# Combining of gathered expert rows: accumulate-DMA into x replaced by plain gathers into a ring in xs_a and pairwise adds on GpSimd

A Trainium2 kernel in raw Bass, reviewed for correctness before it was run.

## The reference

~~~python
import numpy as np
import jax
import jax.numpy as jnp
def _softmax(x, axis=-1):
    return jax.nn.softmax(x, axis=axis)
def _gelu(x):
    return jax.nn.gelu(x, approximate=True)
def _silu(x):
    return jax.nn.silu(x)
def _sigmoid(x):
    return jax.nn.sigmoid(x)
def _layernorm(x, axis=-1, eps=1e-05):
    m = jnp.mean(x, axis=axis, keepdims=True)
    v = jnp.var(x, axis=axis, keepdims=True)
    return (x - m) / jnp.sqrt(v + eps)
def _scatter_add(tgt, idx, src, axis=0):
    return tgt.at[idx].add(src)
def _segment_sum(src, seg, n):
    return jax.ops.segment_sum(src, seg, n)
kernel_name = 'mk_hybrid_d1_jaxref_r8_9f4598'
def setup_inputs(seed: int=0):
    np.random.seed(seed)
    _w = jnp.asarray
    def _L0_attn_a_setup():
        import jax, jax.numpy as jnp
        import numpy as np
        import math
        N_EMBD = 128
        N_HEAD = 16
        HEAD_DIM = N_EMBD // N_HEAD
        BLOCK_SIZE = 256
        ROPE_BASE = 10000.0
        B, T = (4, 256)
        def _rope_cache(n_pos):
            theta = 1.0 / ROPE_BASE ** (jnp.arange(0, HEAD_DIM, 2, dtype=jnp.float32) / HEAD_DIM)
            idx_theta = jnp.arange(n_pos, dtype=jnp.float32)[:, None] * theta[None, :]
            return (jnp.cos(idx_theta), jnp.sin(idx_theta))
        def _apply_rope(x):
            cos, sin = _rope_cache(x.shape[1])
            cos = cos[None, :, None, :]
            sin = sin[None, :, None, :]
            xs = x.reshape(*x.shape[:-1], HEAD_DIM // 2, 2)
            x0, x1 = (xs[..., 0], xs[..., 1])
            out = jnp.stack([x0 * cos - x1 * sin, x1 * cos + x0 * sin], axis=-1)
            return out.reshape(x.shape)
        key = jax.random.key(seed)
        ks = jax.random.split(key, 5)
        x = jax.random.normal(ks[0], (B, T, N_EMBD), dtype=jnp.float32)
        s1 = 1.0 / math.sqrt(N_EMBD)
        W_attn = jax.random.uniform(ks[1], (N_EMBD, 3 * N_EMBD), jnp.float32, -s1, s1)
        b_attn = jax.random.uniform(ks[2], (3 * N_EMBD,), jnp.float32, -s1, s1)
        W_proj = jax.random.uniform(ks[3], (N_EMBD, N_EMBD), jnp.float32, -s1, s1)
        b_proj = jax.random.uniform(ks[4], (N_EMBD,), jnp.float32, -s1, s1)
        return {'x': x, 'W_attn': W_attn, 'b_attn': b_attn, 'W_proj': W_proj, 'b_proj': b_proj}
    _L0_attn_a_in = _L0_attn_a_setup()
    def _L0_attn_b_setup():
        import jax, jax.numpy as jnp
        import numpy as np
        ATT_WIDTH = 64
        def _band_mask(T, width, dtype):
            lower = width // 2
            upper = (width - 1) // 2
            i = jnp.arange(T)[:, None]
            j = jnp.arange(T)[None, :]
            keep = (i - j <= lower) & (j - i <= upper)
            return keep.astype(dtype)
        key = jax.random.key(seed)
        k1, k2, k3, k4 = jax.random.split(key, 4)
        B, T, H, D = (8, 256, 128, 128)
        scale = 1.0 / np.sqrt(H)
        return {'inputs': jax.random.normal(k1, (B, T, H), dtype=jnp.float32), 'WQ': jax.random.normal(k2, (H, D), dtype=jnp.float32) * scale, 'WK': jax.random.normal(k3, (H, D), dtype=jnp.float32) * scale, 'WV': jax.random.normal(k4, (H, D), dtype=jnp.float32) * scale}
    _L0_attn_b_in = _L0_attn_b_setup()
    def _L0_ffn_setup():
        import jax, jax.numpy as jnp
        import numpy as np
        N_HEADS = 4
        key = jax.random.key(seed)
        k1, k2, k3, k4 = jax.random.split(key, 4)
        dmodel, n_experts, expert_size = (128, 64, 128)
        B, S = (4, 256)
        x = jax.random.normal(k1, (B, S, dmodel), dtype=jnp.float32)
        expert_sel = jax.random.normal(k2, (n_experts, dmodel), dtype=jnp.float32) * dmodel ** (-0.5)
        keys = jax.random.normal(k3, (n_experts, dmodel, expert_size), dtype=jnp.float32) * dmodel ** (-0.5)
        values = jax.random.normal(k4, (n_experts, expert_size, dmodel), dtype=jnp.float32) * (n_experts * expert_size) ** (-0.5)
        return {'x': x, 'expert_sel': expert_sel, 'keys': keys, 'values': values}
    _L0_ffn_in = _L0_ffn_setup()
    _d = {'L0_attn_a_x': _L0_attn_a_in['x'], 'L0_attn_a_W_attn': _L0_attn_a_in['W_attn'], 'L0_attn_a_b_attn': _L0_attn_a_in['b_attn'], 'L0_attn_a_W_proj': _L0_attn_a_in['W_proj'], 'L0_attn_a_b_proj': _L0_attn_a_in['b_proj'], 'L0_attn_b_WQ': _L0_attn_b_in['WQ'], 'L0_attn_b_WK': _L0_attn_b_in['WK'], 'L0_attn_b_WV': _L0_attn_b_in['WV'], 'L0_ffn_expert_sel': _L0_ffn_in['expert_sel'], 'L0_ffn_keys': _L0_ffn_in['keys'], 'L0_ffn_values': _L0_ffn_in['values']}
    _x0 = _d['L0_attn_a_x']
    _d['L0_attn_a_x'] = jax.random.normal(jax.random.fold_in(jax.random.key(seed), 1), (8, 512, 128), dtype=_x0.dtype)
    del _x0
    return _d
def reference(L0_attn_a_x, L0_attn_a_W_attn, L0_attn_a_b_attn, L0_attn_a_W_proj, L0_attn_a_b_proj, L0_attn_b_WQ, L0_attn_b_WK, L0_attn_b_WV, L0_ffn_expert_sel, L0_ffn_keys, L0_ffn_values):
    def _L0_attn_a_ref(x, W_attn, b_attn, W_proj, b_proj):
        import jax, jax.numpy as jnp
        import numpy as np
        import math
        N_EMBD = 128
        N_HEAD = 16
        HEAD_DIM = N_EMBD // N_HEAD
        BLOCK_SIZE = 256
        ROPE_BASE = 10000.0
        B, T = (4, 256)
        def _rope_cache(n_pos):
            theta = 1.0 / ROPE_BASE ** (jnp.arange(0, HEAD_DIM, 2, dtype=jnp.float32) / HEAD_DIM)
            idx_theta = jnp.arange(n_pos, dtype=jnp.float32)[:, None] * theta[None, :]
            return (jnp.cos(idx_theta), jnp.sin(idx_theta))
        def _apply_rope(x):
            cos, sin = _rope_cache(x.shape[1])
            cos = cos[None, :, None, :]
            sin = sin[None, :, None, :]
            xs = x.reshape(*x.shape[:-1], HEAD_DIM // 2, 2)
            x0, x1 = (xs[..., 0], xs[..., 1])
            out = jnp.stack([x0 * cos - x1 * sin, x1 * cos + x0 * sin], axis=-1)
            return out.reshape(x.shape)
        Bx, Tx, C = x.shape
        qkv = jnp.einsum('btc,cd->btd', x, W_attn) + b_attn
        q, k, v = jnp.split(qkv, 3, axis=2)
        q = q.reshape(Bx, Tx, N_HEAD, HEAD_DIM).transpose(0, 2, 1, 3)
        k = k.reshape(Bx, Tx, N_HEAD, HEAD_DIM).transpose(0, 2, 1, 3)
        v = v.reshape(Bx, Tx, N_HEAD, HEAD_DIM).transpose(0, 2, 1, 3)
        q = _apply_rope(q)
        k = _apply_rope(k)
        scale = 1.0 / math.sqrt(HEAD_DIM)
        att = jnp.einsum('bhqd,bhkd->bhqk', q, k) * scale
        causal = jnp.tril(jnp.ones((Tx, Tx), dtype=bool))
        att = jnp.where(causal[None, None], att, -jnp.inf)
        att = jax.nn.softmax(att, axis=-1)
        y = jnp.einsum('bhqk,bhkd->bhqd', att, v)
        y = y.transpose(0, 2, 1, 3).reshape(Bx, Tx, C)
        return jnp.einsum('btc,cd->btd', y, W_proj) + b_proj
    def _L0_attn_b_ref(inputs, WQ, WK, WV):
        import jax, jax.numpy as jnp
        import numpy as np
        ATT_WIDTH = 64
        def _band_mask(T, width, dtype):
            lower = width // 2
            upper = (width - 1) // 2
            i = jnp.arange(T)[:, None]
            j = jnp.arange(T)[None, :]
            keep = (i - j <= lower) & (j - i <= upper)
            return keep.astype(dtype)
        B, T, H = inputs.shape
        D = WQ.shape[1]
        scale = jnp.asarray(D, inputs.dtype) ** 0.5
        q = jnp.einsum('bth,hd->btd', inputs, WQ)
        k = jnp.einsum('bth,hd->btd', inputs, WK)
        v = jnp.einsum('bth,hd->btd', inputs, WV)
        score = jnp.einsum('bqd,bkd->bqk', q, k) / scale
        local = _band_mask(T, ATT_WIDTH, score.dtype)
        score = score * local[None, :, :]
        attn = jax.nn.softmax(score, axis=-1)
        return jnp.einsum('bqk,bkd->bqd', attn, v)
    def _L0_ffn_ref(x, expert_sel, keys, values):
        import jax, jax.numpy as jnp
        import numpy as np
        N_HEADS = 4
        B, S, d = x.shape
        n_experts = keys.shape[0]
        xf = x.reshape(-1, d)
        N = xf.shape[0]
        logits = xf @ expert_sel.T
        sel = jax.nn.sigmoid(logits)
        sel_val, sel_idx = jax.lax.top_k(sel, N_HEADS)
        gates = jnp.zeros((N, n_experts), dtype=x.dtype)
        gates = gates.at[jnp.arange(N)[:, None], sel_idx].set(sel_val)
        h = jnp.einsum('nd,kde->nke', xf, keys)
        scores = jax.nn.relu(h) * gates[:, :, None]
        out = jnp.einsum('nke,kev->nv', scores, values)
        return out.reshape(B, S, -1)
    x = L0_attn_a_x
    x = x + _L0_attn_a_ref(_layernorm(x, axis=-1), L0_attn_a_W_attn, L0_attn_a_b_attn, L0_attn_a_W_proj, L0_attn_a_b_proj)
    x = x + _L0_ffn_ref(_layernorm(x, axis=-1), L0_ffn_expert_sel, L0_ffn_keys, L0_ffn_values)
    x = x + _L0_attn_b_ref(_layernorm(x, axis=-1), L0_attn_b_WQ, L0_attn_b_WK, L0_attn_b_WV)
    x = x + _L0_ffn_ref(_layernorm(x, axis=-1), L0_ffn_expert_sel, L0_ffn_keys, L0_ffn_values)
    return x
_drawn_inputs = setup_inputs
def setup_inputs(seed=0):
    import zlib
    import numpy as np
    out = dict(_drawn_inputs(seed))
    spreads = {}
    factors = {}
    for name, (base, spread) in spreads.items():
        noise = np.random.default_rng([zlib.crc32(name.encode()), seed]).standard_normal(out[name].shape)
        drawn = base * np.exp(spread * noise) if base else spread * noise
        out[name] = jnp.asarray(drawn.astype(out[name].dtype))
    for name, factor in factors.items():
        out[name] = (out[name] * factor).astype(out[name].dtype)
    return out
~~~

## The kernel before

This version passed the check below.

Parts that the change does not touch are left out, as marked.

~~~python
from contextlib import ExitStack
from collections import deque
from itertools import count, zip_longest
import concourse.bass as bass
from concourse import mybir
F32 = mybir.dt.float32
BF16 = mybir.dt.bfloat16
I32 = mybir.dt.int32
U32 = mybir.dt.uint32
ALU = mybir.AluOpType
ACT = mybir.ActivationFunctionType
AX = mybir.AxisListType
ENG = mybir.EngineType
P = 128
B, T, C = 8, 512, 128
TT = T // P
NT = B * TT
NH, HD = 16, 8
NP = NH // 2
NE, TOPK = 64, 4
ROWS = B * T * TOPK
HALF = B // 2
PAGES = 128
assert PAGES * P >= ROWS // 2 + NE * (P - 1)
G = 4
U = 6
GROUPS = PAGES // G
STEPS = GROUPS + 2
AHEAD = 5
FILLS = 16
LANES = 4
FLIGHT = 3
PLAIN = tuple((1, b) for b in range(3, B))
PACED_FROM = 5
SHARED = 2
MAGIC = 12582912.0
ROOT_BITS = float(0x5F3759DF)
ROOT_STEPS = 3
EPS = 1e-5
SCALE_A = float(HD) ** -0.5
SCALE_B = float(C) ** -0.5
NEG = -1e30
JOBS = [
    (0, 1, "XT", 2), (0, 4, "Q", 2),
    (1, 0, "MROW1", 0), (1, 2, "K", 2), (1, 4, "RK", -2),
    (2, 1, "Y0", -1), (2, 3, "Y1", -1),
    (3, 0, "Y2", -1), (3, 2, "Y3", -1), (3, 4, "YT", -1),
    (4, 1, "PJ", -1), (4, 4, "TB", -2), (5, 0, "MROW0", 1),
    (5, 1, "V", 1),
    (6, 4, "NT", -1), (7, 1, "LG", -1),
]
SLOT_US = 0.8
FIRST_IT, LAST_IT = -3, B + 2
def there_is(name, b):
    return 0 <= b < B and (name != "TB" or b % HALF == HALF - 1)
def job_numbers():
    n, out = 0, {}
    for it in range(FIRST_IT, LAST_IT + 1):
        for _, _, name, off in JOBS:
# ... lines 60 to 63 left out
BJOBS = [(1, "S01", 0), (3, "S23", 0), (5, "NT", -1), (6, "LG", -1), (7, "P01", 0), (1, "P23", 0), (3, "XT", 1), (5, "O", 0),
         (6, "Q", 1), (7, "K", 1), (1, "RK", -1), (3, "V", 1), (5, "VO", 1), (6, "TB", -1)]
LAST_IT_B = B + 1
WIN = 192
OUTSIDE = T - WIN
PLACES = 14
BESIDE = {(0, 1): {-1: (10,) + 8 * (1,) + 5 * (0,), 0: PLACES * (1,), 1: 2 * (1,) + 12 * (0,)},
# ... lines 71 to 89 left out
QK_UNITS = [(1, ((3, 0),)), (0, ((3, 0),)), (1, ((2, 0), (0, 384))), (0, ((2, 0), (0, 384)))]
MASKED = [(384, 512), (384, 512), (256, 512), (256, 512)]
KQ_UNITS = [(0, ((0, 0),)), (1, ((0, 0),)), (0, ((1, 0), (3, 384))), (1, ((1, 0), (3, 384)))]
PROB_AT = (0, 1024, 512, 1536, 2048)
def group_number(layer, half, s):
    return GROUPS * (2 * layer + half) + s
def uses(n, u):
    return (n - u + U - 1) // U
def transfer_order():
    out = [("scatter", 0, b) for b in range(B)] + [("gather", 0, 0), ("gather", 0, 1)]
    for b in range(-1, LAST_IT_B + 1):
        far, late = b + 3, b - 2
        if b <= 1:
            out.append(("gather", 0, far))
        if 0 <= late < B:
            out.append(("scatter", 1, late))
        if 1 < b < B - 3:
            out.append(("gather", 0, far))
    return out + [("gather", 1, b) for b in range(B)]
def landed_count(kind, layer, b):
    return 16 * TT * TOPK // LANES * (transfer_order().index((kind, layer, b)) + 1)
def early_steps(it, k):
    j = 8 * (it - B) + k - 3
# ... lines 113 to 119 left out
def build(nc, x_d, w_d, bcol_d, wproj_d, bproj_d, trig_row_d, trig_col_d, wqkv_b_d, esel_d, keys_d, values_d, out_d):
    job = job_numbers()
    bjob = bank_numbers()
    with ExitStack() as ctx:
        def sb(name, shape, dt=F32):
            return ctx.enter_context(nc.sbuf_tensor(name, shape, dt))
        def sem(name):
            return ctx.enter_context(nc.semaphore(name))
        qd = nc.dram_tensor("q_parts", [2, NH, 64, T], BF16).ap()
        kd = nc.dram_tensor("k_parts", [2, NH, 64, T], BF16).ap()
        md = nc.dram_tensor("max_rows", [4, 32, T], BF16).ap()
        sorted_d = [nc.dram_tensor(f"sorted_rows{h}", [PAGES * P, C], F32).ap() for h in range(2)]
        result_d = [[nc.dram_tensor(f"result_rows{l}_{h}", [PAGES * P, C], F32).ap() for h in range(2)] for l in range(2)]
# ... lines 133 to 200 left out
        idx8 = sb("idx8", [P, TT, 8], U32)
        idxf = sb("idxf", [P, TT, TOPK])
        best = sb("best_eight", [P, TT, 8])
        oh = sb("one_hot", [P, TT, TOPK, NE], BF16)
        held = sb("rows_held", [P, 2, NE])
        pages = sb("pages_held", [P, 2, NE])
# ... lines 207 to 225 left out
        rpos = sb("rank_pos", [P, TT, NE])
        prods = [v.rearrange("p (t s e) -> p t s e", t=TT, s=TOPK)
                 for v in (ropea[:, :, :].rearrange("p a n -> p (a n)"), ytwo[:, :, :].rearrange("p a n -> p (a n)"))]
        destf = sb("dest_f", [P, TT * TOPK])
        dest = sb("dest", [P, NT * TOPK], I32)
        tile_e = sb("tile_experts", [1, 2 * PAGES], I32)
        ytf = yts[:, :, :, :].rearrange("p b g n -> p (b g) n")
        xs_a = sb("x_scaled", [P, TT * TOPK, C])
        xs_b = vaug[:, :, :, :, :].rearrange("p b t h (a d) -> p b (t h a d)", a=1).rearrange("p b (n c) -> p b n c", c=C)
        probw = ytf[:, 0:4, :].rearrange("p (b a) (r n) -> p b (a r) n", b=2, r=2)
# ... lines 236 to 247 left out
        ps = ctx.enter_context(nc.psum_tensor("ps", [P, 8, 512], F32))
# ... lines 249 to 285 left out
        yrc_done = sem("yrc_done")
        top_seq = sem("top_seq")
        oh_done = sem("oh_done")
        pos_seq = sem("pos_seq")
        prod_done = sem("prod_done")
        dest_seq = sem("dest_seq")
        landed = [sem(f"landed{i}") for i in range(LANES)]
        zeros_made = sem("zeros_made")
        filled = [sem(f"rows_filled{h}") for h in range(2)]
        done_out = sem("done_out")
        bank_ready = [sem(f"bank_ready{i}") for i in range(8)]
        bank_free = [sem(f"bank_free{i}") for i in range(8)]
        own_seq = sem("own_seq")
        band_made = sem("band_made")
        ew_in = sem("expert_weights_in")
        x_in = [sem(f"x_in{i}") for i in range(U)]
        t1_ready, t1_done = sem("t1_ready"), sem("t1_done")
        h_ready, h_done = sem("h_ready"), sem("h_done")
        ktile_done = sem("ktile_done")
        y_ready, y_done = sem("y_ready"), sem("y_done")
        y_sent = [sem(f"y_sent{i}") for i in range(U)]
        scaled = sem("scaled")
        rested = sem("rested")
        added = sem("added")
        ln2 = sem("ln2")
        ln3 = sem("ln3")
        rstd2 = sem("rstd2")
        rstd3 = sem("rstd3")
        root_seq = sem("root_seq")
        strip_seq = sem("strip_seq")
        sum_seq = sem("sum_seq")
        nrow_done = sem("nrow_done")
        expb_done = sem("expb_done")
        rinv_done = sem("rinv_done")
        NCONST = 10
        NCONSTV = 7
        NPOS = 16
        BANDS = 6
        def scatter_chunk(it, k):
            return (it - 2, k - 5) if k >= 5 else (it - 3, k + 3)
        def scaled_rows(layer, b):
            return xs_b[:, b % 2] if layer else xs_a
        gather_buffers = (xs_a, xs_b[:, 0], xs_b[:, 1])
        def gather_buffer(layer, b):
            return b % 3 if layer else 0
        def gathered_rows(layer, b):
            return gather_buffers[gather_buffer(layer, b)]
        def last_reader(layer, b):
            mine = PLAIN.index((layer, b))
            earlier = [n for n in range(mine) if gather_buffer(*PLAIN[n]) == gather_buffer(layer, b)]
            return TOPK * (earlier[-1] + 1) if earlier else 0
        def evacuated(name, b):
            bank, n = bjob[name, b]
            return bank_free[bank], n + 1
        def apart(layer, expert_step):
            table = BESIDE.get((layer, 1 - layer), {})
            for s in range(sum(sum(places) for places in table.values()), STEPS):
                expert_step(layer, 1 - layer, s)
        def table_made(layer, half):
            b = HALF * half + HALF - 1
            return evacuated("TB", b) if layer else (misc_free, job["TB", b] + 1)
        def column_of(engine, half, page):
            at = PAGES * half + page
            return nc.values_load_multi_w_load_instructions(tile_e[0:1, at:at + G], (engine,), min_val=0, max_val=C * (NE - 1),
                                  skip_runtime_bounds_check_because="the page table holds columns of experts")[1]
        block = ctx.enter_context(nc.Block())
        @block.sync
        def _(sp):
            sp.dma_start(x[:, 0:TT, :], x_d.rearrange("(t p) c -> p t c", p=P)[:, 0:TT, :]).then_inc(in_x, 16)
            for dst, src in ((w[:, :], w_d), (bcol[:, :], bcol_d), (trig_col[:, :], trig_col_d),
                             (yt2[:, 0:2 * C], trig_row_d.unsqueeze(0).broadcast_to([P, 2 * C]))):
                sp.dma_start(dst, src).then_inc(in_w, 16)
            for dst, src in ((wproj[:, :], wproj_d), (bproj[:, :], bproj_d.unsqueeze(0).broadcast_to([P, C])),
                             (esel[:, :], esel_d)):
                sp.dma_start(dst, src).then_inc(in_w_later, 16)
            sp.dma_start(x[:, TT:, :], x_d.rearrange("(t p) c -> p t c", p=P)[:, TT:, :]).then_inc(in_x_rest, 16)
# ... lines 362 to 368 left out
            def write_parts(b):
# ... lines 370 to 373 left out
                def write(part, q_rows, k_rows):
                    for d, n, rows in ((qd, 0, q_rows), (kd, 1, k_rows)):
                        if n == 0 or b >= SHARED:
                            for gi in rows:
                                sp.dma_start(d[par, :, 8 * gi:8 * gi + 8, :], part[:, n, :]).then_inc(parts_out, 16)
                sp.wait_ge(act_split, 4 * b + 2)
# ... lines 380 to 429 left out
                if k % 4 == 0 and 0 <= 2 * (it - 7) + k // 4 + 1 < 4:
                    freed_weights(2 * (it - 7) + k // 4 + 1)
            def expert_rows(layer, half):
                for lane in landed:
                    sp.wait_ge(lane, landed_count("scatter", layer, HALF * half + HALF - 1))
                if (layer, half) == (0, 0):
                    sp.wait_ge(pv_done, 4 * B)
                for s in range(GROUPS + AHEAD):
                    if s < GROUPS:
                        n = group_number(layer, half, s)
                        if n >= U:
                            sp.wait_ge(t1_ready, n - U + 1)
                        sp.dma_start(xin[:, G * (n % U):G * (n % U) + G, :],
                                     sorted_d[half].rearrange("(n g p) c -> n p g c", g=G, p=P)[s]).then_inc(x_in[n % U], 16)
                    if s >= AHEAD:
                        n = group_number(layer, half, s - AHEAD)
                        sp.wait_ge(y_done, n + 1)
                        sp.dma_start(result_d[layer][half].rearrange("(n g p) c -> n p g c", g=G, p=P)[s - AHEAD],
                                     yout[:, G * (n % U):G * (n % U) + G, :]).then_inc(y_sent[n % U], 16)
            for layer in range(2):
                for half in range(2):
                    expert_rows(layer, half)
            for b in range(B):
                if (1, b) not in PLAIN:
                    for lane in landed:
                        sp.wait_ge(lane, landed_count("gather", 1, b))
                else:
                    sp.wait_ge(added, TOPK * (PLAIN.index((1, b)) + 1))
                sp.dma_start(out_d.rearrange("(t p) c -> p t c", p=P)[:, TT * b:TT * b + TT, :],
                             x[:, TT * b:TT * b + TT, :]).then_inc(done_out, 16)
            sp.wait_ge(done_out, 16 * B)
        @block.tensor
        def _(pe):
            def begin(name, b):
                n = job[name, b]
                if n:
                    pe.wait_ge(misc_free, n)
            def scores_kq(pr, u):
                g, p = pr // 4, pr % 4
                s = g % 4
                if p == 0 and u == 0:
                    pe.wait_ge(mrow_landed[s], 32 * (g // 4 + 1))
                v = 5 * pr + u
                if v >= 2:
                    pe.wait_ge(exp_done, v - 1)
                def block(hb, pair, j, at):
                    rows, n = slice(64 * hb, 64 * hb + 64), T - P * j
                    return pe.matmul(ps[:, v % 2, at:at + n], kk[rows, s, pair, P * j:P * j + P], qs[rows, s, pair, P * j:T],
                                     start=True, stop=True)
                if u == 4:
# ... lines 480 to 488 left out
            def scores_qk(pr, u):
# ... lines 490 to 497 left out
                def block(hb, pair, i, lo, hi, at, first):
                    rows = slice(64 * hb, 64 * hb + 64)
                    return pe.matmul(bank[:, at:at + hi - lo], qs[rows, s, pair, P * i:P * i + P], kk[rows, s, pair, lo:hi],
                                     start=first, stop=False)
                if u == 4:
# ... lines 503 to 507 left out
                else:
# ... lines 509 to 511 left out
                    lo, hi = MASKED[u]
                rows, a = slice(64 * hb, 64 * hb + 64), (hi - lo) // P
                if n == 0:
                    pe.wait_ge(swapped, 7)
                masked = bank[:, lo:hi].rearrange("p (a n) -> p a n", a=a)
                low, high = ((identb, maskneg), (swapb, maskswap)) if hb == 0 else ((swapb, maskswap), (identb, maskneg))
                yield pe.matmul(masked, low[0][rows, :], low[1][rows, 0:a, :], start=False, stop=False)
                yield pe.matmul(masked[:, :, 64:P], high[0][rows, :], high[1][rows, 0:a, 64:P],
                                start=False, stop=True).then_inc(s1_ready, 1)
            def scores(kq, qk):
# ... lines 522 to 544 left out
            def ranks(bank, layer, b):
                pe.wait_ge(oh_done, B * layer + b + 1)
                for t in range(TT):
                    for e in (t, *range(t)):
                        for c in range(TOPK):
                            pe.matmul(bank[:, NE * t:NE * t + NE], tri[:, :] if e == t else onesb[:, :], oh[:, e, c, :],
                                      start=(e == t and c == 0), stop=(e == max(t - 1, 0) and c == TOPK - 1))
                for t in range(TT):
                    for c in range(TOPK):
                        mm = pe.matmul(bank[:, NE * TT:NE * TT + NE], onesb[:, :], oh[:, t, c, :],
                                       start=(t == 0 and c == 0), stop=(t == TT - 1 and c == TOPK - 1))
                return mm
            def page_table(bank, layer, half):
                pe.wait_ge(own_seq, 5 * (2 * layer + half) + 5)
                return pe.matmul(bank[0:1, 0:PAGES], owner[:, :], ident[:, :], start=True, stop=True)
            def run(name, b):
# ... lines 561 to 574 left out
                elif name in ("Q", "K"):
                    pe.wait_ge(rotated, 12)
                    mm = pe.matmul(misc, wqk[:, "QK".index(name), :], xnt[:, b % 2, 0:T], start=True, stop=True)
                elif name == "V":
                    for t in range(TT):
# ... lines 580 to 761 left out
        def _(act):
            def take(name, b):
                act.wait_ge(misc_ready, job[name, b] + 1)
            def write_k_part(b, part, rows):
                for gi in rows:
                    act.dma_start(kd[b % 2, :, 8 * gi:8 * gi + 8, :], part[:, 1, :]).then_inc(parts_out, 16)
# ... lines 768 to 774 left out
            def scale(layer, b, some):
                xn, rows = xn1[:, b % 2], scaled_rows(layer, b)
                for n in some:
# ... lines 778 to 781 left out
                    else:
                        act.wait_ge(landed[n % LANES], landed_count("scatter", layer, b - 1 - layer) - 16 * (TT - 1 - t))
                    nc.scalar.activation(rows[:, n, :], xn[:, t, :], ACT.Copy,
                                         scale=top[:, TT * b + t, c:c + 1]).then_inc(scaled, 1)
# ... lines 786 to 978 left out
        def _(dve):
            def take(name, b):
                dve.wait_ge(misc_ready, job[name, b] + 1)
            def ln_stats(src, st, mv, rs, b, seq, each=13, applied=None):
                for t in range(TT):
                    nc.vector.bn_stats(st[:, t, :], src[:, t, :]).then_inc(seq, 1)
# ... lines 985 to 992 left out
                dve.wait_ge(seq, each * b + 8)
                nc.vector.tensor_scalar(rs[:, :], mv[:, :, 1], EPS, None, ALU.add).then_inc(seq, 1)
                yield 0.3
            def ln_apply(src, mv, rs, dst, b, seq, rstd):
# ... lines 997 to 1034 left out
            def max_parts(g):
# ... lines 1036 to 1039 left out
                if g:
                    dve.wait_ge(misc_ready, job["MROW0" if g % 2 else "MROW1", (g - 1) // 2] + 1)
                nc.vector.tensor_scalar(mcut[:, 0, :, 0], mblock[:, :, 3], -1.0, None, ALU.mult).then_inc(mrow_seq, 1)
                yield 0.6
                dve.wait_ge(mrow_seq, q + 1)
                nc.vector.tensor_scalar(mcut[:, 1:, :, 0], mx[:, 1:, :], -1.0, None, ALU.mult).then_inc(mrow_seq, 1)
                yield 0.4
                for i in range(2):
# ... lines 1048 to 1078 left out
            def choose(b, exp_done_sem, exp_done_n):
# ... lines 1080 to 1095 left out
                dve.wait_ge(top_seq, q + 9)
                nc.vector.tensor_copy(idxf[:, :, :], idx8[:, :, 0:TOPK]).then_inc(top_seq, 1)
                yield 0.7
                nc.vector.reciprocal(best[:, :, :], best[:, :, :]).then_inc(top_seq, 1)
                dve.wait_ge(top_seq, q + 11)
                nc.vector.tensor_scalar(top[:, TT * (b % B):TT * (b % B) + TT, :], best[:, :, :], -1.0, None, ALU.mult).then_inc(top_seq, 1)
                yield 0.8
                if b:
# ... lines 1104 to 1109 left out
            def positions(b, bank, ready, ready_n, free, free_n):
# ... lines 1111 to 1133 left out
                dve.wait_ge(pos_seq, v + 5)
                nc.vector.tensor_scalar(near_pages[:, :], part_pages[:, :], MAGIC, None, ALU.add).then_inc(pos_seq, 1)
                yield 0.3
                dve.wait_ge(pos_seq, v + 6)
                nc.vector.tensor_scalar(pages[:, q, :], near_pages[:, :], -MAGIC, None, ALU.add).then_inc(pos_seq, 1)
                yield 0.3
                dve.wait_ge(pos_seq, v + 7)
# ... lines 1141 to 1145 left out
                dve.wait_ge(pos_seq, v + 9)
                nc.vector.tensor_scalar(ends[:, h, :], upto[:, :], taken, None, ALU.add).then_inc(pos_seq, 1)
                yield 0.3
                dve.wait_ge(pos_seq, v + 10)
# ... lines 1150 to 1165 left out
            def owners(b):
                layer, half = b // B, b % B // HALF
                q = 5 * (2 * layer + half)
                dve.wait_ge(pos_seq, NPOS * (b + 1))
                nc.vector.tensor_scalar(owned[:, :, :], ends[:, :, :], page_no[:, 0:1], None, ALU.is_le).then_inc(own_seq, 1)
                yield 0.4
                dve.wait_ge(own_seq, q + 1)
# ... lines 1173 to 1183 left out
            def page_columns(b, bank, free):
                at = PAGES * (b % B // HALF)
                nc.vector.tensor_scalar(tile_e[0:1, at:at + PAGES], bank[0:1, 0:PAGES], float(C), None, ALU.mult).then_inc(free, 1)
            def position_products(b):
                dve.wait_ge(pos_seq, NPOS * (b + 1))
                if b:
                    dve.wait_ge(dest_seq, 2 * b)
                nc.vector.tensor_tensor(prods[1], oh[:, :, :, :],
                                        rpos[:, :, :].unsqueeze(2).broadcast_to([P, TT, TOPK, NE]), ALU.mult).then_inc(prod_done, 1)
            def destinations(b):
                dve.wait_ge(prod_done, b + 1)
# ... lines 1195 to 1202 left out
            def expert_step(layer, half, s):
# ... lines 1204 to 1211 left out
                if 1 <= s <= GROUPS:
                    n = group_number(layer, half, s - 1)
                    dve.wait_ge(h_ready, n + 1)
                    if n >= 2:
                        dve.wait_ge(y_ready, n - 1)
                    nc.vector.tensor_scalar(hidt[:, n % 2, :], ps[:, e_bank(2, layer, half, n), :], 0.0, None, ALU.max).then_inc(h_done, 1)
            def add_rows(layer, b):
                xb = x[:, TT * b:TT * b + TT, :]
                for c in range(TOPK):
                    for lane in landed:
                        dve.wait_ge(lane, landed_count("gather", layer, b) - 16 * (TOPK - 1 - c))
                    if c:
                        dve.wait_ge(added, TOPK * PLAIN.index((layer, b)) + c)
                    nc.vector.tensor_tensor(xb, xb, gathered_rows(layer, b)[:, TT * c:TT * c + TT, :], ALU.add).then_inc(added, 1)
            nc.vector.memset(czero, 0.0).then_inc(consts_v, 1)
# ... lines 1227 to 1233 left out
            dve.wait_ge(in_x, 16)
            waiting = deque()
            def finish(*works):
                for work in works:
# ... lines 1238 to 1242 left out
            def between_maxima(us):
                while waiting and us > 0:
                    took = next(waiting[0], None)
                    if took is None:
                        waiting.popleft()
# ... lines 1248 to 1252 left out
            for it, k in slots():
                pr = 8 * it + k + NP
                post, last, nxt = it - 1, it - 2, it + 3
                for u in range(5):
# ... lines 1257 to 1266 left out
                    if at == (1, 4) and 0 <= last < B:
                        place_work = positions(last, misc, misc_ready, job["RK", last] + 1, misc_free, job["RK", last] + 1)
                        next(place_work)
                        waiting.append(place_work)
                        if there_is("TB", last):
                            owner_work = owners(last)
                            waiting.append(owner_work)
                    if at in ((2, 1), (2, 3), (3, 0), (3, 2)) and 0 <= post < B:
                        head_outputs({(2, 1): 0, (2, 3): 1, (3, 0): 2, (3, 2): 3}[at], post)
                    if at == (2, 4):
                        finish(place_work)
                    if at == (4, 1) and 0 <= post < B:
# ... lines 1279 to 1284 left out
                        stats1_work = ln_stats(x[:, TT * b:TT * b + TT, :], st1, mv1, rs1, b, ln1, 9, xn1_done)
                        waiting.append(stats1_work)
                    if at == (4, 0) and 0 <= last < B:
                        send_work = destinations(last)
                        waiting.append(send_work)
                    if at == (4, 3):
                        finish(owner_work)
                    if at == (4, 4):
# ... lines 1293 to 1296 left out
                        if 0 <= nxt < B:
                            if nxt:
                                dve.wait_ge(in_x_rest, 16)
                            stats0_work = ln_stats(x[:, TT * nxt:TT * nxt + TT, :], st0, mv0, rs0, nxt, ln0, 9, xn0_done)
                            waiting.append(stats0_work)
                    if at == (5, 4):
                        finish(stats0_work)
# ... lines 1304 to 1308 left out
                    if at == (7, 2) and 0 <= post < B:
                        route_work = route(post)
                        waiting.append(route_work)
                    between_maxima(SLOT_US if 0 <= pr < B * NP else 99.0)
                for s in early_steps(it, k):
# ... lines 1314 to 1318 left out
            def score_rows(b):
# ... lines 1320 to 1328 left out
                dve.wait_ge(*evacuated("S23", b))
                nc.vector.tensor_scalar(nrow[:, b % 2, :], rowmax[:, b % 2, :], -SCALE_B, None, ALU.mult).then_inc(nrow_done, 1)
            def score_out(b):
                dve.wait_ge(expb_done, 2 * b + 2)
# ... lines 1333 to 1347 left out
                    dve.wait_ge(ln3, 13 * b)
                finish(ln_stats(x[:, TT * b:TT * b + TT, :], st1, mv1, rs1, b, ln3))
                inverse_root(rs1, b, ln3, rstd3)
            def outside_sums(b):
                q = 5 * b
                dve.wait_ge(*evacuated("XT", b))
                nc.vector.tensor_reduce(strips[:, 0:8], xnt[:, b % 2, 0:T].rearrange("p (s n) -> p s n", s=8), AX.X,
                                        ALU.add).then_inc(strip_seq, 1)
                dve.wait_ge(strip_seq, q + 1)
                nc.vector.tensor_copy(strips[:, 8:16], strips[:, 0:8]).then_inc(strip_seq, 1)
                dve.wait_ge(strip_seq, q + 2)
                nc.vector.tensor_tensor(pairs[:, :], strips[:, 0:15], strips[:, 1:16], ALU.add).then_inc(strip_seq, 1)
                dve.wait_ge(strip_seq, q + 3)
                nc.vector.tensor_tensor(four[:, :], pairs[:, 4:11:2], pairs[:, 6:13:2], ALU.add).then_inc(strip_seq, 1)
                dve.wait_ge(strip_seq, q + 4)
                if b:
                    bank, n = bjob["VO", b - 1]
                    dve.wait_ge(bank_ready[bank], n + 1)
                nc.vector.tensor_tensor(outside[:, :], four[:, :], strips[:, 3:10:2], ALU.add).then_inc(strip_seq, 1)
            def combined_stats(b):
                if (0, b) in PLAIN:
                    add_rows(0, b)
                    dve.wait_ge(added, TOPK * (PLAIN.index((0, b)) + 1))
                else:
                    for lane in landed:
                        dve.wait_ge(lane, landed_count("gather", 0, b))
                finish(ln_stats(x[:, TT * b:TT * b + TT, :], st0, mv0, rs0, b, ln2))
                inverse_root(rs0, b, ln2, rstd2)
            def beside(it, place):
                for step in steps_beside(it, place):
                    expert_step(*step)
            apart(0, expert_step)
            dve.wait_ge(band_made, BANDS)
            for b in range(-1, LAST_IT_B + 1):
                r, nxt = b - 1, b + 1
                attend, route, prepare = 0 <= b < B, 0 <= r < B, nxt < B
                if attend:
                    score_rows(b)
                beside(b, 0)
                if route:
                    dve.wait_ge(scaled, 16 * (B + r - 1))
                    finish(ln_apply(x[:, TT * r:TT * r + TT, :], mv1, rs1, xn1[:, r % 2], r, ln3, rstd3))
                beside(b, 1)
                beside(b, 2)
                beside(b, 3)
                if prepare:
                    combined_stats(nxt)
                beside(b, 4)
                if prepare:
                    if nxt:
# ... lines 1398 to 1440 left out
            for b in range(B):
                if (1, b) in PLAIN:
                    add_rows(1, b)
        @block.gpsimd
        def _(pool):
# ... lines 1446 to 1455 left out
            pool.wait_ge(consts, 6)
            g.affine_select(out=ident[:, :], in_=ident[:, :], compare_op=ALU.not_equal, fill=1.0, base=0,
                            pattern=[[-1, P]], channel_multiplier=1).then_inc(consts, 1)
            g.affine_select(out=maskneg[:, :, :], in_=maskneg[:, :, :], compare_op=ALU.is_ge, fill=NEG, base=0,
                            pattern=[[0, 2], [-1, P]], channel_multiplier=1).then_inc(consts, 1)
            g.affine_select(out=tri[:, :], in_=onesb[:, :], compare_op=ALU.is_gt, fill=0.0, base=0,
                            pattern=[[1, P]], channel_multiplier=-1).then_inc(consts, 1)
            pool.wait_ge(consts, 8)
            g.tensor_copy(identb[:, :], ident[:, :]).then_inc(consts, 1)
            g.memset(wbb[:, 0:5 * P], 0.0).then_inc(swapped, 1)
            pool.wait_ge(swapped, 1)
            g.affine_select(out=swapb, in_=swapb, compare_op=ALU.not_equal, fill=1.0, base=64,
                            pattern=[[-1, P]], channel_multiplier=1).then_inc(swapped, 1)
            g.affine_select(out=maskswap, in_=maskswap, compare_op=ALU.is_ge, fill=NEG, base=64,
                            pattern=[[0, 2], [-1, P]], channel_multiplier=1).then_inc(swapped, 1)
            g.affine_select(out=upper, in_=upper, compare_op=ALU.is_ge, fill=NEG, base=-64,
                            pattern=[[0, 2], [-1, P]], channel_multiplier=1).then_inc(swapped, 1)
            pool.wait_ge(swapped, 4)
            g.affine_select(out=swapb, in_=swapb, compare_op=ALU.not_equal, fill=1.0, base=-64,
                            pattern=[[-1, P]], channel_multiplier=1).then_inc(swapped, 1)
            g.affine_select(out=upper, in_=upper, compare_op=ALU.is_ge, fill=0.0, base=-64,
                            pattern=[[0, 2], [0, P]], channel_multiplier=1).then_inc(swapped, 1)
            pool.wait_ge(swapped, 6)
            g.tensor_tensor(maskswap, maskswap, upper, ALU.add).then_inc(swapped, 1)
            transfers, rests = count(), count(1)
            def rest():
                n = next(rests)
                if n > 1:
                    pool.wait_ge(rested, n - 1)
                g.memset(w[:, :], 0.0).then_inc(rested, 1)
            def next_lane():
                n = next(transfers)
                if n >= FLIGHT:
                    pool.wait_ge(landed[(n - FLIGHT) % LANES], 16 * ((n - FLIGHT) // LANES + 1))
                return landed[n % LANES]
            def scatter(layer, b, n):
                lane = next_lane()
                pool.wait_ge(scaled, 16 * (B * layer + b) + n + 1)
                g.indirect_dma_start(sorted_d[b // HALF][:, :], bass.IndirectOffsetOnAxis(dest[:, 16 * b + n:16 * b + n + 1], 0),
                                     scaled_rows(layer, b)[:, n, :], None).then_inc(lane, 16)
            def gather(layer, b):
                if b % HALF == 0:
                    for u in range(U):
                        pool.wait_ge(y_sent[u], 16 * uses(group_number(layer, b // HALF, GROUPS), u))
                adding = (layer, b) not in PLAIN
                if not adding and last_reader(layer, b):
                    pool.wait_ge(added, last_reader(layer, b))
                for c in range(TOPK):
                    for t in range(TT):
                        lane = next_lane()
                        at = 16 * b + TOPK * t + c
                        rows, index = result_d[layer][b // HALF][:, :], bass.IndirectOffsetOnAxis(dest[:, at:at + 1], 0)
                        if adding:
                            g.indirect_dma_start(x[:, TT * b + t, :], None, rows, index, compute_op=ALU.add).then_inc(lane, 16)
                        else:
                            g.indirect_dma_start(gathered_rows(layer, b)[:, TT * c + t, :], None, rows, index).then_inc(lane, 16)
            def norm(b, mv, rs, rstd, dst, done):
                pool.wait_ge(rstd, b + 1)
                for t in range(TT):
                    g.tensor_scalar(dst[:, t, :], x[:, TT * b + t, :], mv[:, t, 0:1], rs[:, t:t + 1],
                                    ALU.subtract, ALU.mult).then_inc(done, 1)
            pool.wait_ge(consts_v, NCONSTV)
            for it, k in slots():
                if k == 5 and 0 <= it - 1 < B:
                    b = it - 1
                    pool.wait_ge(ln1, 9 * b + 9)
                    g.tensor_tensor(rs1[:, :], rs1[:, :], mhalf[:, :], ALU.pow).then_inc(rstd1, 1)
                    if b >= 2:
                        pool.wait_ge(scaled, 16 * (b - 1))
                    norm(b, mv1, rs1, rstd1, xn1[:, b % 2], xn1_done)
                if k == 6 and 0 <= it + 3 < B:
                    b = it + 3
                    pool.wait_ge(ln0, 9 * b + 9)
                    g.tensor_tensor(rs0[:, :], rs0[:, :], mhalf[:, :], ALU.pow).then_inc(rstd0, 1)
                    if b:
                        pool.wait_ge(misc_ready, job["XT", b - 1] + 1)
                    norm(b, mv0, rs0, rstd0, xn0, xn0_done)
                pr = 8 * it + k
# ... lines 1534 to 1560 left out
                if 0 <= b < B:
                    if k == 3:
# ... lines 1563 to 1565 left out
                        g.tensor_tensor(prods[0], oh[:, :, :, :],
                                        rpos[:, :, :].unsqueeze(2).broadcast_to([P, TT, TOPK, NE]), ALU.mult).then_inc(prod_done, 1)
                b, c = scatter_chunk(it, k)
                if 0 <= b < B:
# ... lines 1570 to 1587 left out
            g.memset(band[:, 2, 160:WIN], 0.0).then_inc(band_made, 1)
            gather(0, 0)
            gather(0, 1)
            for b in range(-1, LAST_IT_B + 1):
                far, late = b + 3, b - 2
                if b <= 1:
                    gather(0, far)
                if 0 <= late < B:
                    pool.wait_ge(dest_seq, 2 * (B + late) + 2)
                    pool.wait_ge(ln3, 13 * late + 13)
                    pool.wait_ge(t1_ready, GROUPS * (late // HALF + 1))
                    for n in range(TT * TOPK):
                        scatter(1, late, n)
                        if late >= PACED_FROM:
                            rest()
                if 1 < b < B - 3:
                    gather(0, far)
            for b in range(B):
                gather(1, b)
def kernel(**inputs):
    import numpy as np
# ... lines 1609 to 1632 left out
    args = [nc.dram_tensor(k, v.shape, F32, kind="ExternalInput").ap() for k, v in arrays.items()]
    out = nc.dram_tensor("out", (B * T, C), F32, kind="ExternalOutput").ap()
# ... lines 1635 to 1638 left out
~~~

## The change

For the eleven batches in `SUMMED`, the indirect gathers no longer accumulate into `x` inside the DMA. Each gather lands in one of eight slots of the idle `xs_a` buffer, and GpSimd adds two landed tiles at a time into `x`. The adds are deferred inside `next_lane`, so they use the landing wait that is already there. Consumers wait on a new semaphore, `summed`, instead of on the DMA lanes.

~~~diff
--- before.py
+++ after.py
@@ -31,8 +31,10 @@
 LANES = 4
 FLIGHT = 3
 PLAIN = tuple((1, b) for b in range(3, B))
 PACED_FROM = 5
+RING = 8
+SUMMED = tuple((0, b) for b in range(B)) + tuple((1, b) for b in range(B) if (1, b) not in PLAIN)
 SHARED = 2
 MAGIC = 12582912.0
 ROOT_BITS = float(0x5F3759DF)
 ROOT_STEPS = 3
@@ -306,8 +308,9 @@
         y_sent = [sem(f"y_sent{i}") for i in range(U)]
         scaled = sem("scaled")
         rested = sem("rested")
         added = sem("added")
+        summed = sem("summed")
         ln2 = sem("ln2")
         ln3 = sem("ln3")
         rstd2 = sem("rstd2")
         rstd3 = sem("rstd3")
@@ -333,8 +336,10 @@
         def last_reader(layer, b):
             mine = PLAIN.index((layer, b))
             earlier = [n for n in range(mine) if gather_buffer(*PLAIN[n]) == gather_buffer(layer, b)]
             return TOPK * (earlier[-1] + 1) if earlier else 0
+        def summed_count(layer, b):
+            return TT * TOPK // 2 * (SUMMED.index((layer, b)) + 1)
         def evacuated(name, b):
             bank, n = bjob[name, b]
             return bank_free[bank], n + 1
         def apart(layer, expert_step):
@@ -450,10 +455,9 @@
                 for half in range(2):
                     expert_rows(layer, half)
             for b in range(B):
                 if (1, b) not in PLAIN:
-                    for lane in landed:
-                        sp.wait_ge(lane, landed_count("gather", 1, b))
+                    sp.wait_ge(summed, summed_count(1, b))
                 else:
                     sp.wait_ge(added, TOPK * (PLAIN.index((1, b)) + 1))
                 sp.dma_start(out_d.rearrange("(t p) c -> p t c", p=P)[:, TT * b:TT * b + TT, :],
                              x[:, TT * b:TT * b + TT, :]).then_inc(done_out, 16)
@@ -1368,10 +1372,9 @@
                 if (0, b) in PLAIN:
                     add_rows(0, b)
                     dve.wait_ge(added, TOPK * (PLAIN.index((0, b)) + 1))
                 else:
-                    for lane in landed:
-                        dve.wait_ge(lane, landed_count("gather", 0, b))
+                    dve.wait_ge(summed, summed_count(0, b))
                 finish(ln_stats(x[:, TT * b:TT * b + TT, :], st0, mv0, rs0, b, ln2))
                 inverse_root(rs0, b, ln2, rstd2)
             def beside(it, place):
                 for step in steps_beside(it, place):
@@ -1476,9 +1479,10 @@
             g.affine_select(out=upper, in_=upper, compare_op=ALU.is_ge, fill=0.0, base=-64,
                             pattern=[[0, 2], [0, P]], channel_multiplier=1).then_inc(swapped, 1)
             pool.wait_ge(swapped, 6)
             g.tensor_tensor(maskswap, maskswap, upper, ALU.add).then_inc(swapped, 1)
-            transfers, rests = count(), count(1)
+            transfers, rests, sums, ringed = count(), count(1), count(), count()
+            unsummed = deque()
             def rest():
                 n = next(rests)
                 if n > 1:
                     pool.wait_ge(rested, n - 1)
@@ -1486,9 +1490,17 @@
             def next_lane():
                 n = next(transfers)
                 if n >= FLIGHT:
                     pool.wait_ge(landed[(n - FLIGHT) % LANES], 16 * ((n - FLIGHT) // LANES + 1))
+                    if unsummed and unsummed[0][0] == n - FLIGHT:
+                        add_rows(*unsummed.popleft()[1:])
                 return landed[n % LANES]
+            def add_rows(tile, slot):
+                n = next(sums)
+                if n >= TT // 2:
+                    pool.wait_ge(summed, n - TT // 2 + 1)
+                two = x[:, tile - 1:tile + 1, :]
+                g.tensor_tensor(two, two, xs_a[:, slot - 1:slot + 1, :], ALU.add).then_inc(summed, 1)
             def scatter(layer, b, n):
                 lane = next_lane()
                 pool.wait_ge(scaled, 16 * (B * layer + b) + n + 1)
                 g.indirect_dma_start(sorted_d[b // HALF][:, :], bass.IndirectOffsetOnAxis(dest[:, 16 * b + n:16 * b + n + 1], 0),
@@ -1501,13 +1513,19 @@
                 if not adding and last_reader(layer, b):
                     pool.wait_ge(added, last_reader(layer, b))
                 for c in range(TOPK):
                     for t in range(TT):
+                        number = TT * TOPK * transfer_order().index(("gather", layer, b)) + TT * c + t
                         lane = next_lane()
                         at = 16 * b + TOPK * t + c
                         rows, index = result_d[layer][b // HALF][:, :], bass.IndirectOffsetOnAxis(dest[:, at:at + 1], 0)
                         if adding:
-                            g.indirect_dma_start(x[:, TT * b + t, :], None, rows, index, compute_op=ALU.add).then_inc(lane, 16)
+                            j = next(ringed)
+                            if j >= RING:
+                                pool.wait_ge(summed, (j - RING) // 2 + 1)
+                            g.indirect_dma_start(xs_a[:, j % RING, :], None, rows, index).then_inc(lane, 16)
+                            if t % 2:
+                                unsummed.append((number, TT * b + t, j % RING))
                         else:
                             g.indirect_dma_start(gathered_rows(layer, b)[:, TT * c + t, :], None, rows, index).then_inc(lane, 16)
             def norm(b, mv, rs, rstd, dst, done):
                 pool.wait_ge(rstd, b + 1)
~~~

## The check

The check is the build for the chip, then a run in the instruction-level simulator with its race detector on. The run must end, and the outputs must be finite and agree with the reference within bounds. The ways it can end:

A. it passes
B. a data race: two accesses to the same memory (SBUF, PSUM or DRAM) that nothing orders, a PSUM bank conflict among them
C. a semaphore race: a wait that different increments can meet, or an increment or clear that is not ordered with a wait and can change what the wait sees
D. deadlock or hang: instructions wait on each other for ever, whether the build finds the cycle, the simulator stops, or the run times out
E. NaN or inf turns up in an output or on the way
F. wrong values: finite, but they differ from the reference by more than the check allows
G. a read of memory that was never written or still holds another tile's data, or an access out of bounds
H. the build refuses the kernel: no space, an operand or instruction that the hardware rules do not allow, or a check of the builder such as low-precision accumulation
I. the chip stops the program with an error

## The review, before the run

**Transfer numbers.** Each group of `transfer_order()` makes 16 `next_lane` calls, and `number = TT*TOPK*index + TT*c + t` equals the transfer counter. An odd-t entry N is popped at transfer N+3, after the wait for N. Transfer N-1 was waited for one call earlier. Both tiles have therefore landed before the add reads them. Safe.

**Pairing.** A batch makes 16 gathers, so j and t share parity. `xs_a[:, slot-1:slot+1, :]` and `x[:, tile-1:tile+1, :]` are both [128, 2, 128] F32. Safe.

**Adds into x.** Within a batch, add n touches the same tiles as add n-2. `pool.wait_ge(summed, n - TT // 2 + 1)` waits for n-1 increments, which are adds 0 to n-2. Safe.

**Counts.** There are 8 adds per batch, so `summed_count` is 8·(index+1) and the total is 88. GpSimd alone increments `summed`, in order. DVE reads `x` after `summed_count(0, b)`. SP sends `x` after `summed_count(1, b)`. Safe.

**Entering the ring.** Scatter (0,7) reads slots 0–7 as transfers 112–119. Gather (0,0) starts at transfer 128, after 125 has landed. ACT's writes are ordered through `scaled`. Safe.

**Deadlock.** The last add of a batch needs the next group to reach its third `next_lane`.
- (0,3) needs gather (0,4), which waits for `y_sent` of half 1. Those 34 steps end at place 1 of iteration 1, and `combined_stats(3)` runs in iteration 2.
- (0,4) needs scatter (1,0), so it needs `dest_seq` and `scaled` for batch 0. DVE already requires `scaled` through (1,0) in iteration 3, before `combined_stats(4)`. The visible loop has only `r = b - 1` for routing, so the destinations of batch 0 belong to an earlier iteration.
- (0,5) to (0,7) repeat that pattern, and (1,2) is flushed by (1,3).

No cycle found.

**Ring reuse.** `pool.wait_ge(summed, (j - RING) // 2 + 1)` protects each slot among the adding gathers. Safe.

**Leaving the ring: least trust.** `gather_buffers[0]` is also `xs_a`, and `gather_buffer(1, 3)` is 0. The plain gather (1,3) therefore writes `xs_a[:, 0..15, :]` directly after the last ring batch, (1,2). The plain branch has no wait on `summed`. Its only guard is `last_reader`, which is 0 for the first `PLAIN` entry and counts only `added`.

The last four adds are:
- add 84 on slots 0–1
- add 85 on slots 2–3
- add 86 on slots 4–5
- add 87 on slots 6–7

Let n0 be the first transfer of (1,3).
- `next_lane(n0)` issues add 86 after `summed >= 85`, so add 84 is done and slots 0–1 are free.
- `next_lane(n0+2)` issues add 87 after `summed >= 86`, so add 85 is done and slots 2–3 are free.
- Transfers n0+4 and n0+5 write slots 4–5, which need `summed >= 87`. Transfers n0+6 and n0+7 write slots 6–7, which need `summed >= 88`. GpSimd never waits for either value.

The landing waits in between are for n0-2 to n0+4. Those are DMAs, and their completion does not signal that an add has finished reading.

Program order on the issuing queue is the only link from add 86 to the DMA write. The Trainium skill ("GPSIMD Engine Reference") says consecutive Pool instructions are no barrier between the cores and that completion is known through the semaphore. This kernel also waits on its own engine's semaphores elsewhere, as in `rest()` and `position_products`.

With simulated timing the add should finish well before the write, so the values would probably be right. The exposure is to the race detector. If it treats an earlier Pool read as ordered before a later Pool-issued DMA, the change passes.

**Numerics and build.** The adds are F32 and keep the order over c. There is one extra semaphore, and the gather call has the form already used for plain batches. GpSimd touches SBUF only. No concern.

Chances: A 0.31, B 0.57, C 0.02, D 0.04, E 0.01, F 0.02, G 0.01, H 0.01, I 0.01

Forecast: B

## The result

The version failed with a data race.

~~~text
RaceCondition: Single-core race (core 0)
WRITE(x_scaled) without proper synchronization with prior op READ(x_scaled) which is Pool instruction #916, but this WRITE is only synchronized with Pool instructions through #913. The current op is SDMA packets on SWDGE queue 0 (qPoolDynamic) engines 0,1,2,3,4,5,6,7,8,9,10,11,12,13,14,15 (#436 on engine 0).
Prior Instruction I-26682 :  PL TensorTensor wait:S[summed]>=85 out=[dt.float32@x_res_set+1024:[[4096, 128], [1, 256]]] in=[dt.float32@x_res_set+1024:[[4096, 128], [1, 256]], dt.float32@x_scaled_set+512:[[2048, 128], [1, 256]]] op=AluOpType.add  update:S[summed]++1
Current Instruction I-26703 :  PL DMACopy out=[dt.float32@x_scaled_set+512:[[2048, 128], [1, 128]]] in=[dt.float32@result_rows1_0_set:[[128, 16384], [1, 128]], dt.int32@dest_set+49:[[128, 128], [1, 1]], R[Pool_last_index_26701]] queue=qPoolDynamic mode=Copy oob_is_err=True cce_op=AluOpType.bypass single_packet=False ant_dge_precooked=False  update:S[landed0]+=16
~~~

## The repair

A later version passed the same check. Against the failing version:

~~~diff
--- before.py
+++ after.py
@@ -324,19 +324,19 @@
         NCONSTV = 7
         NPOS = 16
         BANDS = 6
         def scatter_chunk(it, k):
             return (it - 2, k - 5) if k >= 5 else (it - 3, k + 3)
         def scaled_rows(layer, b):
             return xs_b[:, b % 2] if layer else xs_a
         gather_buffers = (xs_a, xs_b[:, 0], xs_b[:, 1])
         def gather_buffer(layer, b):
-            return b % 3 if layer else 0
+            return (b + 1) % 3 if layer else 0
         def gathered_rows(layer, b):
             return gather_buffers[gather_buffer(layer, b)]
         def last_reader(layer, b):
             mine = PLAIN.index((layer, b))
             earlier = [n for n in range(mine) if gather_buffer(*PLAIN[n]) == gather_buffer(layer, b)]
             return TOPK * (earlier[-1] + 1) if earlier else 0
         def summed_count(layer, b):
             return TT * TOPK // 2 * (SUMMED.index((layer, b)) + 1)
         def evacuated(name, b):
@@ -1506,18 +1506,20 @@
                 g.indirect_dma_start(sorted_d[b // HALF][:, :], bass.IndirectOffsetOnAxis(dest[:, 16 * b + n:16 * b + n + 1], 0),
                                      scaled_rows(layer, b)[:, n, :], None).then_inc(lane, 16)
             def gather(layer, b):
                 if b % HALF == 0:
                     for u in range(U):
                         pool.wait_ge(y_sent[u], 16 * uses(group_number(layer, b // HALF, GROUPS), u))
                 adding = (layer, b) not in PLAIN
                 if not adding and last_reader(layer, b):
                     pool.wait_ge(added, last_reader(layer, b))
+                if not adding and gather_buffer(layer, b) == 0:
+                    pool.wait_ge(summed, summed_count(*SUMMED[-1]))
                 for c in range(TOPK):
                     for t in range(TT):
                         number = TT * TOPK * transfer_order().index(("gather", layer, b)) + TT * c + t
                         lane = next_lane()
                         at = 16 * b + TOPK * t + c
                         rows, index = result_d[layer][b // HALF][:, :], bass.IndirectOffsetOnAxis(dest[:, at:at + 1], 0)
                         if adding:
                             j = next(ringed)
                             if j >= RING:
~~~

## Which parts matter

Each of these was run through the same check:

- only the part of the repair at lines 333 to 333 (from `return b % 3 if layer else 0`) of the failing version: failed with a data race, as before
- only the part of the repair at lines 1515 to 1515 (from `for c in range(TOPK):`) of the failing version: deadlocked ("DeadlockException: Deadlock detected! / simulate(): machine quiescent with 5 timeline(s) still parked — deadlock: /   core 0 I-23567: parked on SemWait { wait: SyncWait { sync_type: semaphore, id: 147, ant_name: Some("landed0"), wait_mode: sem_ge_imm, wait_value: Some(1744), wait_reg: None }, receive_overhead_ns: 11 }")

## Why

**The fault.** `gather_buffers[0]` is `xs_a`, which is also the memory of the new ring. With `return b % 3 if layer else 0`, the first plain gather, (1,3), gets buffer 0 directly after (1,2), the last batch that uses the ring. The adding branch protects a slot with `pool.wait_ge(summed, (j - RING) // 2 + 1)`. The plain branch has no wait on `summed`. Its only guard is `last_reader`, which is 0 for the first entry of `PLAIN` and counts only `added`.

**The order of events.** `SUMMED` has 11 batches of 8 adds, so (1,2) owns adds 80 to 87. Let n0 be the first transfer of (1,3). ("gather", 1, 3) has index 27 in `transfer_order()`, so n0 is 432.

- Adds 86 and 87 belong to transfers n0-3 and n0-1, so they are issued by `next_lane` at n0 and n0+2.
- Add 86 waits for `summed >= 85`, which frees slots 0 and 1.
- Add 87 waits for `summed >= 86`, which frees slots 2 and 3.
- Transfer n0+4 writes slot 4. That needs add 86 complete, which means `summed >= 87`, and GpSimd never waits for that value.

**The message fits this count.** The prior instruction carries `wait:S[summed]>=85` and reads `x_scaled_set+512`, which is slots 4 and 5: this is add 86. The DMA reads `dest_set+49` = 16·3 + 4·0 + 1, so it is batch 3, t = 0, c = 1, going to slot 4. It increments `landed0`, and 436 % 4 is 0. The distance from #913 to #916 fits add 85, two gathers and add 86, if each gather counts as one Pool instruction. Landings waited for in between belong to DMAs and do not record the end of an add. Slots 6 and 7, read by add 87, have the same gap by the code, but the printed message names one pair.

**The repair.** Both hunks are needed.

- The new wait, `pool.wait_ge(summed, summed_count(*SUMMED[-1]))`, supplies the ordering. It requires 88, so every ring add has completed before a plain gather writes `xs_a`. This is a real dependency on the readers and cures the race.
- `(b + 1) % 3` orders nothing. It gives (1,3) and (1,4) the two `xs_b` buffers and makes (1,5) the first and only plain user of `xs_a`. Run alone, it still raced. That message is not printed. By the code, (1,5) has `last_reader` 0 and no wait on `summed`, so the same gap has only moved.

**Why the wait alone deadlocks.** It stands in `gather(1, 3)` before the loop. The last two adds stand later in Pool's code order, inside the `next_lane` calls of that same loop at n0 and n0+2. Before the loop only adds 0 to 85 have been issued, so `summed` can reach 86 and never 88. Pool waits for instructions behind its own wait.

The printed wait, `landed0` at 1744, is 16·109, the landing of transfer 432. That is the DVE `add_rows(1, 3)` value for c = 0: 1792 - 48. Pool's `next_lane` at transfer 435 would ask for the same value, but Pool cannot get that far. So the printed line is most likely DVE, a victim of the cycle. The other four parked timelines are not printed.

With the rotation, adds 86 and 87 are issued during (1,3), well before the wait at the head of (1,5), so both parts together pass.

**Not settled.** The runs do not show where the rotation-only version raced, nor whether any value was wrong in the failing run.

## On a chip

Harm is unlikely, and no chip run is shown. The Trainium skill ("GPSIMD Engine Reference") says that consecutive Pool instructions are not a barrier between the Q7 cores and that a pair of those cores generates the DMA descriptors. Before transfer n0+4 Pool waits for the landing of n0+1, and going by the skill's figures (about 2 µs fixed per DMA, about 2.6 cycles per element for a two-input add of 256 elements) the add would normally be finished, by timing and not by any wait.

## The review in hindsight

The review was right in the letter and the place. The deciding step was to follow `xs_a` under its other name: "`gather_buffers[0]` is also `xs_a`, and `gather_buffer(1, 3)` is 0", and then to list the last four adds by slot against the values Pool really waits for.

Its statement that transfers n0+4 and n0+5 "need `summed >= 87`", a value that "GpSimd never waits for", is exactly the pair the tool printed: add 86 against the write of slot 4. It also showed why slots 0 to 3 are covered, which explains why the report begins at slot 4.

It kept 0.31 for a pass in case the detector treated an earlier Pool read as ordered before a later Pool-issued DMA. The run settles that question: it does not. No real flaw affects the result.

## What to carry to other kernels

When a change gives an idle buffer a second use, list every later writer of that memory under all its names, and check that each one is ordered after the new readers, by a wait whose count covers the last reader of those bytes or, where one engine issues both the compute reads and the later write, by an explicit drain of that engine between them, and not only by the wait it had before. Do not count on GpSimd's program order to put its compute reads before a DMA it issues later; the detector did not accept it here. When work is deferred into a later call, a wait on the same engine for its final count must come after the call that issues it: the same wait deadlocked at the head of (1,3) and passed at the head of (1,5).
